# Per-block spill and reload of the third-layer activations, an unrolled prologue for the node batches, and a reweighted interleave of edge tiles with node work

A Trainium2 kernel in raw Bass, reviewed for correctness before it was run.

## The reference

~~~python
import numpy as np
import jax
import jax.numpy as jnp
def _softmax(x, axis=-1):
    return jax.nn.softmax(x, axis=axis)
def _gelu(x):
    return jax.nn.gelu(x, approximate=True)
def _silu(x):
    return jax.nn.silu(x)
def _sigmoid(x):
    return jax.nn.sigmoid(x)
def _layernorm(x, axis=-1, eps=1e-05):
    m = jnp.mean(x, axis=axis, keepdims=True)
    v = jnp.var(x, axis=axis, keepdims=True)
    return (x - m) / jnp.sqrt(v + eps)
def _scatter_add(tgt, idx, src, axis=0):
    return tgt.at[idx].add(src)
def _segment_sum(src, seg, n):
    return jax.ops.segment_sum(src, seg, n)
kernel_name = 'mk_gnn_preln_d4_gnn_r64_c60fce'
def setup_inputs(seed: int=0):
    np.random.seed(seed)
    _w = jnp.asarray
    def _rec_inputs():
        import jax
        import jax.numpy as jnp
        _gk = jax.random.key(seed)
        x = -0.0001006 + 1 * jax.random.normal(jax.random.fold_in(_gk, 1), (50000, 96), jnp.float32)
        src = jax.random.randint(jax.random.fold_in(_gk, 2), (12500,), 0, 50000, jnp.int32)
        dst = jnp.minimum((50000 * jax.random.uniform(jax.random.fold_in(_gk, 3), (12500,)) ** 2.0).astype(jnp.int32), 49999)
        _o = jnp.argsort(dst, stable=True)
        src = src[_o]
        dst = dst[_o]
        edge_attr_32 = 0.000196303 + 1.00016 * jax.random.normal(jax.random.fold_in(_gk, 12), (12500, 32), jnp.float32)
        edge_weight = jax.random.uniform(jax.random.fold_in(_gk, 14), (12500,), jnp.float32, 0.0, 0.999998)
        return (x, src, dst, edge_attr_32, edge_weight)
    x, src, dst, edge_attr_32, edge_weight = _rec_inputs()
    def _L0_gnn_setup():
        import jax, jax.numpy as jnp
        import numpy as np
        N = 50000
        E = 12500
        D = 96
        def gcn_conv(x, row, col, ew, W, b):
            n = x.shape[0]
            h = x @ W
            deg = jax.ops.segment_sum(ew, col, num_segments=n) + 1.0
            dinv = jnp.where(deg > 0, jax.lax.rsqrt(deg), 0.0)
            norm = dinv[row] * ew * dinv[col]
            agg = jax.ops.segment_sum(h[row] * norm[:, None], col, num_segments=n)
            agg = agg + h * (dinv * dinv)[:, None]
            return agg + b
        key = jax.random.key(seed)
        ks = jax.random.split(key, 8)
        x = jax.random.normal(ks[0], (N, D), dtype=jnp.float32)
        edge_index = jax.random.randint(ks[1], (2, E), 0, N, dtype=jnp.int32)
        edge_weight = jax.random.uniform(ks[2], (E,), dtype=jnp.float32)
        batch = jnp.zeros((N,), dtype=jnp.int32)
        s = 1.0 / np.sqrt(D)
        W1 = jax.random.normal(ks[3], (D, D), dtype=jnp.float32) * s
        b1 = jnp.zeros((D,), dtype=jnp.float32)
        W2 = jax.random.normal(ks[4], (D, D), dtype=jnp.float32) * s
        b2 = jnp.zeros((D,), dtype=jnp.float32)
        return {'x': x, 'edge_index': edge_index, 'edge_weight': edge_weight, 'batch': batch, 'W1': W1, 'b1': b1, 'W2': W2, 'b2': b2}
    _L0_gnn_all = _L0_gnn_setup()
    _L0_gnn_in = {k: v for k, v in _L0_gnn_all.items() if k in ('W1', 'b1', 'W2', 'b2')}
    del _L0_gnn_all
    def _L1_gnn_setup():
        import jax, jax.numpy as jnp
        import numpy as np
        N_NODES = 50000
        N_EDGES = 12500
        D_IN = 96
        D_HID = 96
        def _sage_conv(x, src, dst, Wl, b, Wr, n_nodes):
            msg = x[src]
            agg = jax.ops.segment_sum(msg, dst, num_segments=n_nodes)
            cnt = jax.ops.segment_sum(jnp.ones((src.shape[0],), x.dtype), dst, num_segments=n_nodes)
            agg = agg / jnp.maximum(cnt, 1.0)[:, None]
            return agg @ Wl.T + b + x @ Wr.T
        key = jax.random.key(seed)
        ks = jax.random.split(key, 8)
        x = jax.random.normal(ks[0], (N_NODES, D_IN), dtype=jnp.float32)
        edge_index = jax.random.randint(ks[1], (2, N_EDGES), 0, N_NODES, dtype=jnp.int64)
        s1 = 1.0 / np.sqrt(D_IN)
        s2 = 1.0 / np.sqrt(D_HID)
        W1l = jax.random.uniform(ks[2], (D_HID, D_IN), jnp.float32, -s1, s1)
        b1 = jax.random.uniform(ks[3], (D_HID,), jnp.float32, -s1, s1)
        W1r = jax.random.uniform(ks[4], (D_HID, D_IN), jnp.float32, -s1, s1)
        W2l = jax.random.uniform(ks[5], (D_HID, D_HID), jnp.float32, -s2, s2)
        b2 = jax.random.uniform(ks[6], (D_HID,), jnp.float32, -s2, s2)
        W2r = jax.random.uniform(ks[7], (D_HID, D_HID), jnp.float32, -s2, s2)
        return {'x': x, 'edge_index': edge_index, 'W1l': W1l, 'b1': b1, 'W1r': W1r, 'W2l': W2l, 'b2': b2, 'W2r': W2r}
    _L1_gnn_all = _L1_gnn_setup()
    _L1_gnn_in = {k: v for k, v in _L1_gnn_all.items() if k in ('W1l', 'b1', 'W1r', 'W2l', 'b2', 'W2r')}
    del _L1_gnn_all
    def _L2_gnn_setup():
        import jax, jax.numpy as jnp
        import numpy as np
        N, E = (50000, 12500)
        ND, ED = (96, 32)
        def _gelu(x):
            return jax.nn.gelu(x, approximate=False)
        key = jax.random.key(seed)
        ks = jax.random.split(key, 16)
        s = lambda fan_in: 1.0 / np.sqrt(fan_in)
        inp = {'x': jax.random.normal(ks[0], (N, ND), jnp.float32), 'edge_index': jax.random.randint(ks[1], (2, E), 0, N, jnp.int32), 'edge_attr': jax.random.normal(ks[2], (E, ED), jnp.float32), 'mW1': jax.random.uniform(ks[3], (ND + ED, ND), jnp.float32, -s(ND + ED), s(ND + ED)), 'mb1': jnp.zeros((ND,), jnp.float32), 'mW2': jax.random.uniform(ks[4], (ND, ND), jnp.float32, -s(ND), s(ND)), 'mb2': jnp.zeros((ND,), jnp.float32), 'gW1': jax.random.uniform(ks[5], (ND + ED, ND), jnp.float32, -s(ND + ED), s(ND + ED)), 'gb1': jnp.zeros((ND,), jnp.float32), 'gW2': jax.random.uniform(ks[6], (ND, 1), jnp.float32, -s(ND), s(ND)), 'gb2': jnp.zeros((1,), jnp.float32), 'uW1': jax.random.uniform(ks[7], (2 * ND, ND), jnp.float32, -s(2 * ND), s(2 * ND)), 'ub1': jnp.zeros((ND,), jnp.float32), 'uW2': jax.random.uniform(ks[8], (ND, ND), jnp.float32, -s(ND), s(ND)), 'ub2': jnp.zeros((ND,), jnp.float32), 'ln_g': jnp.ones((ND,), jnp.float32), 'ln_b': jnp.zeros((ND,), jnp.float32)}
        return inp
    _L2_gnn_all = _L2_gnn_setup()
    _L2_gnn_in = {k: v for k, v in _L2_gnn_all.items() if k in ('mW1', 'mb1', 'mW2', 'mb2', 'gW1', 'gb1', 'gW2', 'gb2', 'uW1', 'ub1', 'uW2', 'ub2', 'ln_g', 'ln_b')}
    del _L2_gnn_all
    def _L3_gnn_setup():
        import jax, jax.numpy as jnp
        import numpy as np
        K = 16
        ALPHA = 0.1
        key = jax.random.key(seed)
        k1, k2 = jax.random.split(key)
        N, E, D = (50000, 12500, 96)
        x = jax.random.normal(k1, (N, D), dtype=jnp.float32)
        edge_index = jax.random.randint(k2, (2, E), 0, N, dtype=jnp.int64)
        return {'x': x, 'edge_index': edge_index}
    _L3_gnn_all = _L3_gnn_setup()
    _L3_gnn_in = {k: v for k, v in _L3_gnn_all.items() if k in ()}
    del _L3_gnn_all
    return {'x': x, 'src': src, 'dst': dst, 'edge_attr_32': edge_attr_32, 'edge_weight': edge_weight, 'L0_gnn_W1': _L0_gnn_in['W1'], 'L0_gnn_b1': _L0_gnn_in['b1'], 'L0_gnn_W2': _L0_gnn_in['W2'], 'L0_gnn_b2': _L0_gnn_in['b2'], 'L1_gnn_W1l': _L1_gnn_in['W1l'], 'L1_gnn_b1': _L1_gnn_in['b1'], 'L1_gnn_W1r': _L1_gnn_in['W1r'], 'L1_gnn_W2l': _L1_gnn_in['W2l'], 'L1_gnn_b2': _L1_gnn_in['b2'], 'L1_gnn_W2r': _L1_gnn_in['W2r'], 'L2_gnn_mW1': _L2_gnn_in['mW1'], 'L2_gnn_mb1': _L2_gnn_in['mb1'], 'L2_gnn_mW2': _L2_gnn_in['mW2'], 'L2_gnn_mb2': _L2_gnn_in['mb2'], 'L2_gnn_gW1': _L2_gnn_in['gW1'], 'L2_gnn_gb1': _L2_gnn_in['gb1'], 'L2_gnn_gW2': _L2_gnn_in['gW2'], 'L2_gnn_gb2': _L2_gnn_in['gb2'], 'L2_gnn_uW1': _L2_gnn_in['uW1'], 'L2_gnn_ub1': _L2_gnn_in['ub1'], 'L2_gnn_uW2': _L2_gnn_in['uW2'], 'L2_gnn_ub2': _L2_gnn_in['ub2'], 'L2_gnn_ln_g': _L2_gnn_in['ln_g'], 'L2_gnn_ln_b': _L2_gnn_in['ln_b']}
def reference(x, src, dst, edge_attr_32, edge_weight, L0_gnn_W1, L0_gnn_b1, L0_gnn_W2, L0_gnn_b2, L1_gnn_W1l, L1_gnn_b1, L1_gnn_W1r, L1_gnn_W2l, L1_gnn_b2, L1_gnn_W2r, L2_gnn_mW1, L2_gnn_mb1, L2_gnn_mW2, L2_gnn_mb2, L2_gnn_gW1, L2_gnn_gb1, L2_gnn_gW2, L2_gnn_gb2, L2_gnn_uW1, L2_gnn_ub1, L2_gnn_uW2, L2_gnn_ub2, L2_gnn_ln_g, L2_gnn_ln_b):
    import jax
    import jax.numpy as jnp
    def _L0_gnn_ref(x, edge_index, edge_weight, batch, W1, b1, W2, b2):
        import jax, jax.numpy as jnp
        import numpy as np
        N = 50000
        E = 12500
        D = 96
        def gcn_conv(x, row, col, ew, W, b):
            n = x.shape[0]
            h = x @ W
            deg = jax.ops.segment_sum(ew, col, num_segments=n) + 1.0
            dinv = jnp.where(deg > 0, jax.lax.rsqrt(deg), 0.0)
            norm = dinv[row] * ew * dinv[col]
            agg = jax.ops.segment_sum(h[row] * norm[:, None], col, num_segments=n)
            agg = agg + h * (dinv * dinv)[:, None]
            return agg + b
        row, col = (edge_index[0], edge_index[1])
        h = jax.nn.relu(gcn_conv(x, row, col, edge_weight, W1, b1))
        h = jax.nn.relu(gcn_conv(h, row, col, edge_weight, W2, b2))
        return h
    def _L1_gnn_ref(x, edge_index, W1l, b1, W1r, W2l, b2, W2r):
        import jax, jax.numpy as jnp
        import numpy as np
        N_NODES = 50000
        N_EDGES = 12500
        D_IN = 96
        D_HID = 96
        def _sage_conv(x, src, dst, Wl, b, Wr, n_nodes):
            msg = x[src]
            agg = jax.ops.segment_sum(msg, dst, num_segments=n_nodes)
            cnt = jax.ops.segment_sum(jnp.ones((src.shape[0],), x.dtype), dst, num_segments=n_nodes)
            agg = agg / jnp.maximum(cnt, 1.0)[:, None]
            return agg @ Wl.T + b + x @ Wr.T
        src, dst = (edge_index[0], edge_index[1])
        n = x.shape[0]
        h = _sage_conv(x, src, dst, W1l, b1, W1r, n)
        h = jax.nn.elu(h)
        h = _sage_conv(h, src, dst, W2l, b2, W2r, n)
        return h
    def _L2_gnn_ref(x, edge_index, edge_attr, mW1, mb1, mW2, mb2, gW1, gb1, gW2, gb2, uW1, ub1, uW2, ub2, ln_g, ln_b):
        import jax, jax.numpy as jnp
        import numpy as np
        N, E = (50000, 12500)
        ND, ED = (96, 32)
        def _gelu(x):
            return jax.nn.gelu(x, approximate=False)
        src, dst = (edge_index[0], edge_index[1])
        edge_input = jnp.concatenate([x[src], edge_attr], axis=-1)
        messages = _gelu(edge_input @ mW1 + mb1) @ mW2 + mb2
        gates = jax.nn.sigmoid(_gelu(edge_input @ gW1 + gb1) @ gW2 + gb2)
        aggregated = jax.ops.segment_sum(messages * gates, dst, num_segments=x.shape[0])
        combined = jnp.concatenate([x, aggregated], axis=-1)
        update = _gelu(combined @ uW1 + ub1) @ uW2 + ub2
        h = x + update
        mu = jnp.mean(h, axis=-1, keepdims=True)
        var = jnp.mean(jnp.square(h - mu), axis=-1, keepdims=True)
        return (h - mu) * jax.lax.rsqrt(var + 1e-05) * ln_g + ln_b
    def _L3_gnn_ref(x, edge_index):
        import jax, jax.numpy as jnp
        import numpy as np
        K = 16
        ALPHA = 0.1
        N = x.shape[0]
        loop = jnp.arange(N, dtype=edge_index.dtype)
        row = jnp.concatenate([edge_index[0], loop])
        col = jnp.concatenate([edge_index[1], loop])
        deg = jax.ops.segment_sum(jnp.ones_like(col, dtype=x.dtype), col, num_segments=N)
        deg_inv_sqrt = jnp.where(deg > 0, jax.lax.rsqrt(jnp.maximum(deg, 1e-30)), 0.0)
        norm = (deg_inv_sqrt[row] * deg_inv_sqrt[col])[:, None]
        h = x
        for _ in range(K):
            h_neighbors = jax.ops.segment_sum(norm * h[row], col, num_segments=N)
            h = (1.0 - ALPHA) * h_neighbors + ALPHA * x
        return h
    edge_index = jnp.stack([src, dst])
    batch0 = jnp.zeros((50000,), jnp.int32)
    h = jnp.maximum(_layernorm(x, axis=-1), 0.0)
    x = x + _L0_gnn_ref(h, edge_index, edge_weight, batch0, L0_gnn_W1, L0_gnn_b1, L0_gnn_W2, L0_gnn_b2)
    h = jnp.maximum(_layernorm(x, axis=-1), 0.0)
    x = x + _L1_gnn_ref(h, edge_index, L1_gnn_W1l, L1_gnn_b1, L1_gnn_W1r, L1_gnn_W2l, L1_gnn_b2, L1_gnn_W2r)
    h = jnp.maximum(_layernorm(x, axis=-1), 0.0)
    x = x + _L2_gnn_ref(h, edge_index, edge_attr_32, L2_gnn_mW1, L2_gnn_mb1, L2_gnn_mW2, L2_gnn_mb2, L2_gnn_gW1, L2_gnn_gb1, L2_gnn_gW2, L2_gnn_gb2, L2_gnn_uW1, L2_gnn_ub1, L2_gnn_uW2, L2_gnn_ub2, L2_gnn_ln_g, L2_gnn_ln_b)
    h = jnp.maximum(_layernorm(x, axis=-1), 0.0)
    x = x + _L3_gnn_ref(h, edge_index)
    return x
_drawn_inputs = setup_inputs
def setup_inputs(seed=0):
    import zlib
    import numpy as np
    out = dict(_drawn_inputs(seed))
    spreads = {'L0_gnn_b1': (0.0, 0.1),
     'L0_gnn_b2': (0.0, 0.1),
     'L2_gnn_mb1': (0.0, 2.0),
     'L2_gnn_mb2': (0.0, 2.0),
     'L2_gnn_gb1': (0.0, 2.0),
     'L2_gnn_ub1': (0.0, 0.314),
     'L2_gnn_ub2': (0.0, 0.1),
     'L2_gnn_ln_g': (1.0, 0.2),
     'L2_gnn_ln_b': (0.0, 0.1)}
    factors = {'edge_attr_32': 8.0,
     'L2_gnn_mW1': 8.0,
     'L2_gnn_mW2': 8.0,
     'L2_gnn_gW1': 8.0,
     'L2_gnn_gW2': 8.0}
    for name, (base, spread) in spreads.items():
        noise = np.random.default_rng([zlib.crc32(name.encode()), seed]).standard_normal(out[name].shape)
        drawn = base * np.exp(spread * noise) if base else spread * noise
        out[name] = jnp.asarray(drawn.astype(out[name].dtype))
    for name, factor in factors.items():
        out[name] = (out[name] * factor).astype(out[name].dtype)
    return out
~~~

## The kernel before

This version passed the check below.

Parts that the change does not touch are left out, as marked.

~~~python
import concourse.bass as bass
from concourse import mybir
from contextlib import ExitStack
F32 = mybir.dt.float32
I32 = mybir.dt.int32
ALU = mybir.AluOpType
ACT = mybir.ActivationFunctionType
P = 125
F = 96
FE = 32
NN = 50000
NE = 12500
T = NE // P
KT = 20
CH = 4
NC = KT // CH
EB = T // KT
NB = NN // P // KT
SLOTS = 20
STEPS = 16
ALPHA = 0.1
EPS = 1e-5
FAR = float(1 << 20)
WN = ["W1", "W2", "WR1", "WL1", "WR2", "WL2", "MW1", "MW2", "GW1", "UA", "UB", "UW2"]
WC = {n: i * F for i, n in enumerate(WN)}
GW2 = len(WN) * F
BC = {n: GW2 + 1 + i for i, n in enumerate(["b1", "s1", "mb", "gb", "ub"])}
WCOLS = GW2 + 6
ED = ["src", "dst", "nxt", "prv"]
def gnn_kernel(nc, x, edges, ew, dst_rows, attr, wts, lnp, ident_in, place, out):
    ctx = ExitStack()
    with ctx:
        def sb(name, shape, dt=F32):
            return ctx.enter_context(nc.sbuf_tensor(name, shape, dt))
        def sem(name):
            return ctx.enter_context(nc.semaphore(name))
        def dram(name, shape):
            return nc.dram_tensor(name, shape, F32).ap()
        V, A, PE = nc.vector, nc.scalar, nc.tensor
        EQ = sb("EQ", [P, T, P])
        XD = sb("XD", [P, T, F])
        HD = sb("HD", [P, T, F])
        M = sb("M", [P, SLOTS, F + FE])
        LX = [sb(f"LX{i}", [P, KT, F]) for i in range(2)]
        LH = [sb(f"LH{i}", [P, KT, F]) for i in range(2)]
        R = M[:].rearrange("p s f -> p (s f)")[:, 0:KT * F].rearrange("p (k f) -> p k f", k=KT)
        HT = sb("HT", [F + 1, 3, CH * P])
        UT = sb("UT", [F + 1, 3, CH * P])
        TE = sb("TE", [128, 2, CH * P])
        TR = sb("TR", [F, 2, CH * P])
        W = sb("W", [128, WCOLS])
        LNG = sb("LNG", [P, 2 * F])
# ... lines 53 to 75 left out
        SB = 25
        def spread(b):
            return HD[:].rearrange("p t f -> p (t f)")[:, b % 3 * SB * P:(b % 3 + 1) * SB * P]
        PT = [ctx.enter_context(nc.psum_tensor(f"PT{i}", [128, 512], F32)) for i in range(2)]
        PA = [ctx.enter_context(nc.psum_tensor(f"PA{i}", [128, 512], F32)) for i in range(2)]
        PB = [ctx.enter_context(nc.psum_tensor(f"PB{i}", [128, 512], F32)) for i in range(2)]
        PS = [ctx.enter_context(nc.psum_tensor(f"PS{i}", [128, 512], F32)) for i in range(2)]
# ... lines 83 to 85 left out
        tabS = [t[NE:2 * NE, :].rearrange("(p t) f -> p t f", t=T) for t in tab]
        x3 = dram("x3", [NE, F]).rearrange("(p t) f -> p t f", t=T)
        xb = x.rearrange("(b p k) f -> b p k f", p=P, k=KT)
        ob = out.rearrange("(b p k) f -> b p k f", p=P, k=KT)
        s_const = sem("s_const")
        s_bc = [sem(f"s_bc{b}") for b in range(T // SB)]
# ... lines 92 to 100 left out
        s_xd = sem("s_xd")
        s_xl = [sem(f"s_xl{i}") for i in range(2)]
        s_hl = [sem(f"s_hl{i}") for i in range(2)]
        s_bn = sem("s_bn")
        s_ln = sem("s_ln")
        s_xb = sem("s_xb")
        s_norm = sem("s_norm")
        s_tp = sem("s_tp")
        s_tev = sem("s_tev")
        s_a = sem("s_a")
        s_aev = sem("s_aev")
        s_eh = sem("s_eh")
        s_elu = sem("s_elu")
        s_b = sem("s_b")
        s_bev = sem("s_bev")
        s_fin = sem("s_fin")
        s_row = sem("s_row")
        s_rst = sem("s_rst")
        s_m0 = [sem(f"s_m0{i}") for i in range(NC)]
        s_attr = [sem(f"s_attr{i}") for i in range(NC)]
        s_g = [sem(f"s_g{i}") for i in range(SLOTS)]
        s_turn = sem("s_turn")
        s_sc = sem("s_sc")
        s_msg = sem("s_msg")
        s_seg = sem("s_seg")
        s_agg = sem("s_agg")
        s_hd = sem("s_hd")
        s_gate = sem("s_gate")
        s_gu = sem("s_gu")
        s_tb = sem("s_tb")
        s_x3r = sem("s_x3r")
        s_x3 = sem("s_x3")
        s_res = sem("s_res")
        s_out = sem("s_out")
        block = ctx.enter_context(nc.Block())
        def lane_rows(view, b):
            return view[bass.ds(b, 1)].rearrange("o p k f -> (o p) k f")
        def w(name, k=F):
            return W[0:k, WC[name]:WC[name] + F]
        def bias(name):
            return W[0:F, BC[name]:BC[name] + 1]
        PRE = NB // 2 - STEPS // 2
        S_CHUNKS = EB * 3 * NC
        N_CHUNKS = PRE * 2 * 3 * NC
        S_ROWS = EB * 2 * NC
        S_NORM = EB * 5 * NC
        S_STAT, N_STAT = EB * 5, PRE * 2 * 5
        NORM_D = S_NORM + PRE * 10 * NC
        NORM_N = NORM_D + 5 * EB
        LN_OPS = 18
        class Count:
            def __init__(self):
                self.t = self.a = self.b = self.e = self.stat = self.norm = 0
                self.v = self.fin = self.row = self.xg0 = 0
        class Fixed:
            def __init__(self, reg, first, pair=0):
                self.reg, self.first, self.pair = reg, first, pair
            def __call__(self, per, base):
                return base if self.reg is None else self.reg * per + base
        A_D = S_CHUNKS + N_CHUNKS
        B_D = S_CHUNKS + S_ROWS + N_CHUNKS
        LAGS = {"g1": 0, "g2": 0, "s1": 0, "s2": 0, "l2": 3}
        STAGES = list(LAGS)
        DC = T // CH
        def plan():
# ... lines 166 to 168 left out
            for g in STAGES:
                lag = LAGS[g]
                last = 2 if g in ("g2", "s2") else 3
                for s in range(DC + lag + last + 1):
# ... lines 173 to 199 left out
                    if g == "l2" and msg < DC:
                        no[g, "tm", msg] = t
                        t += 1
            return no, used_t, used_a, t, a, b
        no, used_t, used_a, T_N, A_N, B_N = plan()
        def slots(g):
            lag, last = LAGS[g], 2 if g in ("g2", "s2") else 3
            ok = lambda c: c if 0 <= c < DC else None
            for s in range(DC + lag + last + 1):
                m = g == "l2"
                yield (ok(s - lag), ok(s - lag - 1), ok(s - lag - 2) if last == 3 else None, ok(s - lag - last),
                       ok(s) if m else None, ok(s - 1) if m else None, ok(s - 2) if m else None)
        NO_SLOT = (None,) * 7
        GATE = CH * F
        def slots_after(g):
            before = NO_SLOT
            for now in slots(g):
                yield now, before
                before = now
            yield NO_SLOT, before
        def b_end(kind, nl, b0, step, lane, i):
            hid = 2 if kind == "S" else 1
            n = [0, hid * nl, 2 * hid * nl][step] * NC
            return b0 + n + (lane * NC + i + 1) * (hid if step < 2 else 1)
        def ut_free(kind, nl, b0, step, lane, i):
            if i >= 3:
                return b_end(kind, nl, b0, step, lane, i - 3)
            q = step * nl + lane - 1
            return b0 - 2 + i if q < 0 else b_end(kind, nl, b0, q // nl, q % nl, i + 2)
        PAIRS = [[0, 1], [2, 3], [4]]
        def seg(rnd, t):
            return rnd * T + t
        N_SLOTS = 6 * (NC + 2)
        HALF, PAUSE = 28, 3
        LEAD, END, TAIL = 6, 38, 22
        def tiles_by(k):
            k = min(k, N_SLOTS - 1)
            if k < HALF + PAUSE:
                return min(T, LEAD + (T - LEAD) * (k + 1) // HALF)
            return T + (T - END - TAIL) * (k + 1 - HALF - PAUSE) // (N_SLOTS - HALF - PAUSE)
        @block.sync
        def _(sp):
            sp.dma_start(W[:], wts).then_inc(s_const, 16)
            sp.dma_start(ident[:], ident_in).then_inc(s_const, 16)
            sp.dma_start(plc[:], place).then_inc(s_const, 16)
            sp.dma_start(ei[:], edges.rearrange("j p t -> p j t")).then_inc(s_const, 16)
            sp.dma_start(dg[:], ew).then_inc(s_const, 16)
            sp.dma_start(LNG[:], lnp.partition_broadcast(P)).then_inc(s_const, 16)
            for b in range(T // SB):
                if b >= 3:
                    sp.wait_ge(s_eq, b - 2)
                sp.dma_start(spread(b).bitcast(I32),
                             dst_rows[b * SB * P:(b + 1) * SB * P].partition_broadcast(P)).then_inc(s_bc[b], 16)
            sp.wait_ge(s_zero, 1)
            nm = nmap.rearrange("(p k) j -> p (k j)", p=P)
            for k in range(2):
                sp.dma_start(nm[:, k * 400:(k + 1) * 400], LH[0][:, 0:5, :].rearrange("p k f -> p (k f)")[:, 0:400])\
                    .then_inc(s_mapz, 16)
            def s_store(k, b, lane):
                sp.dma_start(tabS[k][:, b * KT:(b + 1) * KT, :], LH[lane][:]).then_inc(s_hl[lane], 16)
            norm = fin = row = 0
            for pair in PAIRS:
                n0 = norm
                for step in range(3):
                    for lane, b in enumerate(pair):
                        base = n0 + (step * len(pair) + lane) * NC
                        sp.wait_ge(s_norm, base + NC)
                        s_store([0, 2, 4][step], b, lane)
                        if step < 2:
                            row += 1
                            sp.wait_ge(s_row, row)
                            sp.dma_start(tabS[[1, 3][step]][:, b * KT:(b + 1) * KT, :], R).then_inc(s_rst, 16)
                for lane, b in enumerate(pair):
                    base = n0 + (4 * len(pair) + lane) * NC
                    sp.wait_ge(s_norm, base + NC)
                    s_store(5, b, lane)
                    s_store(6, b, lane)
                norm = n0 + 5 * len(pair) * NC
            def n_load(lane, b, fin):
                sp.wait_ge(s_fin, fin)
                sp.dma_start(LX[lane][:], lane_rows(xb, b)).then_inc(s_xl[lane], 16)
            def n_store(lane, b, fin):
                sp.wait_ge(s_fin, fin)
                sp.dma_start(lane_rows(ob, b), LH[lane][:]).then_inc(s_hl[lane], 16)
            sp.wait_ge(s_fin, EB)
            with sp.Fori(0, PRE) as r:
                for lane in range(2):
                    n_load(lane, r * 2 + (NB - 2 * PRE + lane), r * 2 + (EB - 1 + lane))
                for lane in range(2):
                    n_store(lane, r * 2 + (NB - 2 * PRE + lane), r * 2 + (EB + lane + 1))
            sp.wait_ge(s_hl[0], 16 * (5 * 3 + PRE))
            sp.wait_ge(s_hl[1], 16 * (5 * 2 + PRE))
            sp.wait_ge(s_rst, 16 * 2 * EB)
            def first_messages(c):
                k = c % NC * CH
                if c >= NC:
                    sp.wait_ge(s_seg, seg(1, (c - NC + 1) * CH))
                sp.dma_start(M[:, k:k + CH, 0:F], tabS[0][:, c * CH:(c + 1) * CH, :]).then_inc(s_m0[c % NC], 16)
            for c in range(2 * NC):
                first_messages(c)
            for k in range(1, 5):
                for b in range(EB):
                    if k in (1, 3):
                        sp.wait_ge(s_hd, (k // 2) * EB + b + 1)
                    else:
                        sp.wait_ge(s_norm, NORM_D + (k // 2) * EB + b + 1)
                    sp.dma_start(tabD[k][:, b * KT:(b + 1) * KT, :], HD[:, b * KT:(b + 1) * KT, :])\
                        .then_inc(s_tb, 16)
                    if k == 1 and b + 2 < EB:
                        for c in range((b + 2) * NC, (b + 3) * NC):
                            first_messages(c)
            for c in range(DC):
                k = c % NC * CH
                sp.wait_ge(s_seg, seg(5, (c - NC + 1) * CH))
                sp.dma_start(M[:, k:k + CH, F:F + FE], attr[:, c * CH:(c + 1) * CH, :]).then_inc(s_attr[c % NC], 16)
            for b in range(EB):
                sp.wait_ge(s_hd, 2 * EB + b + 1)
                sp.dma_start(tabD[5][:, b * KT:(b + 1) * KT, :], HD[:, b * KT:(b + 1) * KT, :])\
                    .then_inc(s_tb, 16)
            sp.wait_ge(s_x3r, 1)
            sp.dma_start(x3, XD[:]).then_inc(s_x3, 16)
            sp.wait_ge(s_tp, T_N)
            for lane in range(2):
                n_load(lane, lane, EB + 2 * PRE)
            with sp.Fori(0, STEPS // 2) as r:
                for i in range(2):
                    for b in range(EB):
                        if (i, b) == (1, EB - 1):
                            for lane in range(2):
                                n_store(lane, r * 2 + lane, r * 2 + (EB + 2 * PRE + lane + 1))
                                sp.dma_start(LX[lane][:], lane_rows(xb, r * 2 + (2 + lane)))\
                                    .then_inc(s_xl[lane], 16)
                        sp.wait_ge(s_hd, r * (2 * EB) + (3 * EB + i * EB + b + 1))
                        sp.dma_start(tabD[6 - i][:, b * KT:(b + 1) * KT, :], HD[:, b * KT:(b + 1) * KT, :])\
                            .then_inc(s_tb, 16)
            sp.wait_ge(s_seg, seg(6 + STEPS, 0))
            sp.wait_ge(s_hd, (3 + STEPS) * EB)
            sp.wait_ge(s_tb, 16 * (5 + STEPS) * EB)
            sp.dma_start(XD[:], x3).then_inc(s_x3, 16)
            sp.wait_ge(s_x3, 32)
            for lane in range(2):
                sp.wait_ge(s_xl[lane], 16 * (NB // 2 + 1))
                sp.wait_ge(s_hl[lane], 16 * (5 * (3 - lane) + NB // 2))
            sp.wait_ge(s_out, 16 * T)
        @block.gpsimd
        def _(gp):
            gp.wait_ge(s_const, 96)
            def source_rows(pair):
                for lane, b in enumerate(pair):
                    if b >= 2:
                        gp.wait_ge(s_fin, b - 1)
                    for k in range(KT):
                        t = b * KT + k
                        gp.indirect_dma_start(LX[lane][:, k, :], None, x,
                                              bass.IndirectOffsetOnAxis(ei[:, 0, t:t + 1], 0))\
                            .then_inc(s_xg[lane], 16)
            def source_map(t0, t1):
                for t in range(t0, t1):
                    gp.indirect_dma_start(mg[:, t, :], None, nmap,
                                          bass.IndirectOffsetOnAxis(ei[:, 0, t:t + 1], 0))\
                        .then_inc(s_mapg, 16)
            source_rows(PAIRS[0])
            for t in range(T):
                gp.indirect_dma_start(XD[:, t, :], None, x,
                                      bass.IndirectOffsetOnAxis(ei[:, 1, t:t + 1], 0)).then_inc(s_xd, 16)
            gp.wait_ge(s_deg, 1)
            gp.wait_ge(s_mapz, 32)
            for t in range(T):
# ... lines 368 to 375 left out
            def gather(table, rnd, reg=None, between=None):
                for t in range(T):
                    if t % CH == 0:
# ... lines 379 to 381 left out
                        gp.wait_ge(s_seg, n if reg is None else reg * (2 * T) + n)
                        gp.sem_inc(s_turn, 1)
                    gp.indirect_dma_start(M[:, t % SLOTS, 0:F], None, table,
                                          bass.IndirectOffsetOnAxis(sidx[:, t:t + 1], 0))\
                        .then_inc(s_g[t % SLOTS], 16)
            def add_ln_b(lane, r, n0):
                gp.wait_ge(s_norm, r * (10 * NC) + (n0 + (4 + lane + 1) * NC))
                nc.gpsimd.tensor_tensor(LX[lane][:], LX[lane][:],
                                        LNG[:, F:2 * F].unsqueeze(1).broadcast_to([P, KT, F]),
                                        ALU.add).then_inc(s_xb, 1)
            def finish(lane, r, n0):
                gp.wait_ge(s_norm, r * (10 * NC) + (n0 + (8 + lane + 1) * NC))
                nc.gpsimd.tensor_tensor(LH[lane][:], LX[lane][:], LH[lane][:], ALU.add).then_inc(s_fin, 1)
            with gp.Fori(0, PRE) as r:
                for lane in range(2):
                    add_ln_b(lane, r, S_NORM)
# ... lines 398 to 404 left out
            for lane in range(2):
                k = tiles_by((3 + lane) * (NC + 2) + NC - 1 + 3)
                place_n[-(-(k + 4) // CH) * CH] = lane
            with gp.Fori(0, STEPS // 2) as r:
                for i in range(2):
                    gp.wait_ge(s_tb, r * (2 * 16 * EB) + 16 * EB * (5 + i))
                    gp.sem_inc(s_turn, 1)
                    def node_sums(t):
                        if i * T + t in place_n:
# ... lines 414 to 424 left out
        def landed(g, t):
            return 16 * (g * (T // SLOTS) + t // SLOTS + 1)
        @block.scalar
        def _(act):
# ... lines 429 to 434 left out
            def steps(r0, kind, lanes, batch):
                t0, a0, st0, f0 = c.t, c.a, c.stat, c.fin
                nl = len(lanes)
                for step in range(3):
                    for lane in lanes:
                        q = step * nl + lane
                        X, H = LX[lane], LH[lane]
                        if step < 2:
                            act.wait_ge(s_ln, r0(LN_OPS * 5 * nl, LN_OPS * (st0 + q + 1)))
                            if kind == "S" and (batch[lane] >= 2 or step > 0):
                                act.wait_ge(s_hl[lane], 16 * (5 * (batch[lane] // 2) + step))
                            if kind == "N" and step == 0:
                                act.wait_ge(s_hl[lane], r0(16, 16 * (5 * (3 - lane) + r0.pair)))
                        for i in range(NC + 2):
                            if i < NC and step < 2:
# ... lines 450 to 462 left out
                for j, func in ((3, ACT.Identity), (4, ACT.Relu)):
                    for lane in lanes:
                        st = j * nl + lane
                        act.wait_ge(s_ln, r0(LN_OPS * 5 * nl, LN_OPS * (st0 + st + 1)))
                        src = LH[lane] if j == 3 else LX[lane]
                        for i in range(NC):
                            norm(src, LH[lane], i, func, (st0 + st) % 2)
            def a_evac(n, func, bname, r0, per, e, eper, free):
                act.wait_ge(s_a, r0(per, n + 1))
# ... lines 472 to 487 left out
            for i, pair in enumerate(PAIRS):
# ... lines 489 to 493 left out
                c.stat += 5 * len(pair)
            with act.Fori(0, PRE) as r:
                steps(Fixed(r, False), "N", range(2), None)
            c.t += N_CHUNKS
            c.a += N_CHUNKS
            c.e += PRE * 2 * NC
            c.stat += N_STAT
            one = Fixed(None, False)
            def d_norm(b, func=ACT.Relu, X=XD):
                n = c.stat - S_STAT - N_STAT
                act.wait_ge(s_ln, LN_OPS * (c.stat + 1))
# ... lines 505 to 570 left out
            c.t, c.a, c.b = T_N, A_N, B_N
            with act.Fori(0, STEPS // 2) as r:
                steps(Fixed(r, False, PRE), "N", range(2), None)
        @block.tensor
        def _(pe):
# ... lines 576 to 582 left out
            for t in range(T):
                segsum(0, t, dg[:, t, :], 2)
            def trans(n, r0, per, rows, width=F):
                if not (r0.first and n < 2):
                    pe.wait_ge(s_tev, r0(per, n - 1))
                for k in range(CH):
                    last = PE.transpose(PT[n % 2][0:width, k * P:(k + 1) * P], rows(k), ident[:])
                last.then_inc(s_tp, 1)
            def rows_out(n, r0, per, parts, cols=F):
# ... lines 592 to 597 left out
                last.then_inc(s_b, 1)
                return last
            def steps(r0, kind, lanes, sums=None):
                nl = len(lanes)
# ... lines 602 to 608 left out
                for step in range(3):
                    for lane in lanes:
                        q = step * nl + lane
                        st = c.norm + q * NC
                        for i in range(NC + 2):
                            k_ = q * (NC + 2) + i
                            if i < NC:
                                pe.wait_ge(s_norm, r0(5 * nl * NC, st + i + 1))
                                trans(c.t + q * NC + i, r0, per, lambda k: LH[lane][:, i * CH + k, :])
                            between(k_, 1)
                            if 1 <= i <= NC:
# ... lines 620 to 647 left out
            for i, pair in enumerate(PAIRS):
# ... lines 649 to 653 left out
                c.norm += 5 * NC * nl
            with pe.Fori(0, PRE) as r:
                steps(Fixed(r, False), "N", range(2))
            c.b += N_CHUNKS - 6 * NC
            c.e += PRE * 2 * NC
            one = Fixed(None, False)
            def d_t(g, kind, ch):
# ... lines 661 to 668 left out
                else:
                    pe.wait_ge(s_agg, STAGES.index(g) * DC + ch + 1)
                    trans(no[g, kind, ch], one, 0, lambda k: LX[b % 2][:, i * CH + k, :])
            def d_a(n, parts):
                pe.wait_ge(s_aev, n - 1)
# ... lines 674 to 677 left out
            def ring(buf, n, h):
                return lambda k: buf[0:h, n % 3, k * P:(k + 1) * P]
            for g in STAGES:
                if g in ("s1", "l2"):
# ... lines 682 to 737 left out
            c.e += DC
            with pe.Fori(0, STEPS // 2) as r:
                summed = 0
                def sums(n):
# ... lines 742 to 748 left out
        def _(dve):
# ... lines 750 to 807 left out
            def elu(e, u, r0, eper, uper, free):
# ... lines 809 to 812 left out
                else:
                    dve.wait_ge(s_b, r0(uper, free))
                V.tensor_scalar(TE[0:F, e % 2, :], TE[0:F, e % 2, :], 1.0, -1.0, ALU.min, ALU.add)\
                    .then_inc(s_eh, 1)
                dve.wait_ge(s_eh, r0(eper, e + 1))
                V.tensor_tensor(UT[0:F, u % 3, :], TE[0:F, e % 2, :], TR[:, e % 2, :], ALU.add).then_inc(s_elu, 1)
            def pb(n, cols=F):
                return PB[n % 2][0:P, 0:CH * cols].rearrange("p (k f) -> p k f", k=CH)
            def affine(X, H, shift, beat=None):
                gb = [LNG[:, j * F:(j + 1) * F].unsqueeze(1).broadcast_to([P, KT, F]) for j in range(2)]
# ... lines 823 to 835 left out
            V.memset(HT[F:F + 1, :, :], 1.0)
            V.memset(LH[0][:, 0:5, :], 0.0).then_inc(s_zero, 1)
            V.memset(UT[F:F + 1, :, :], 1.0).then_inc(s_init, 1)
            dve.wait_ge(s_const, 96)
# ... lines 840 to 885 left out
            def b_use(n, r0, per, kind, X, H, i, to=None):
# ... lines 887 to 898 left out
                op.then_inc(s_bev, 1)
                return op
            def steps(r0, kind, lanes, batch, row0, sums=None):
                nl = len(lanes)
# ... lines 903 to 911 left out
                def norm3(lane, beat=None):
                    X, H, slot = LX[lane], LH[lane], (c.stat + 2 * nl + lane) % 2
                    if kind == "S":
                        dve.wait_ge(s_hl[lane], 16 * (5 * (batch[lane] // 2) + 2))
                    dve.wait_ge(s_ln, r0(lnper * LN_OPS, LN_OPS * (c.stat + 2 * nl + lane + 1)))
                    for k in range(KT):
# ... lines 918 to 926 left out
                for lane in lanes:
                    if kind == "S":
                        dve.wait_ge(s_xg[lane], 16 * KT * (batch[lane] // 2 + 1))
                    else:
                        dve.wait_ge(s_xl[lane], r0(16, 16 * (r0.pair + 1)))
                    for i in range(NC):
                        other = (0, c.stat) if lane == 1 else None
                        bn_chunk(LX[lane], lane, i, r0, lnper, other, 4 * i if i < 4 else 16, 4 if i < 4 else 2)
                        if sums is not None and lane == 1:
                            sums(LEAD * (i + 1) // NC)
                    if nl == 1:
                        ln_rest(0, 0)
                for step in range(3):
                    for lane in lanes:
                        q = step * nl + lane
                        X, H = LX[lane], LH[lane]
# ... lines 943 to 946 left out
                        if kind == "S" and step == 2:
                            dve.wait_ge(s_hl[lane], 16 * (5 * (batch[lane] // 2) + 3))
                        for i in range(NC + 1):
                            k_ = q * (NC + 2) + i
# ... lines 951 to 956 left out
                            if i == 0 and nl == 2 and step == 0 and lane == 0:
                                ln_rest(1, 1, 0, LEAD, n0)
                            if i >= 1:
                                if hidden:
# ... lines 961 to 984 left out
                def end_beat(n):
                    nonlocal end
                    end += n
                    if sums is not None:
                        sums(2 * T - TAIL - END + min(end, END))
                if nl == 2:
                    ln_rest(7, 1, 0, 2 * T - TAIL - END, 2 * T - TAIL - END + 4)
                    end = 4
                for lane in lanes:
                    X, H = LX[lane], LH[lane]
# ... lines 995 to 1002 left out
                    if lane == nl - 1:
                        ln_rest(4 * nl + lane, lane, 0, 2 * T - TAIL - 4, 2 * T - TAIL)
                if kind == "S":
                    for lane in lanes:
                        dve.wait_ge(s_norm, c.norm + (4 * nl + lane + 1) * NC)
                        dve.sem_inc(s_fin, 1)
                c.b = b
                return row
            row = 0
            for i, pair in enumerate(PAIRS):
# ... lines 1013 to 1018 left out
                if i == 1:
                    dve.wait_ge(s_mapg, 16 * T)
                    has, own = ef[:, 3, :], ef[:, 2, :]
                    V.tensor_scalar(has, mg[:, :, 0], 1.0, None, ALU.min)
                    V.tensor_scalar(own, slot1, -1.0, -float(NE), ALU.mult, ALU.add)
                    dve.drain()
# ... lines 1025 to 1034 left out
                    V.tensor_copy(sidx[:], own).then_inc(s_slot, 1)
            with dve.Fori(0, PRE) as r:
                steps(Fixed(r, False), "N", range(2), None, 0)
            c.b += N_CHUNKS - 6 * NC
            c.a += N_CHUNKS
            c.e += PRE * 2 * NC
            c.stat += N_STAT
            one = Fixed(None, False)
            LN_D = S_STAT + N_STAT
# ... lines 1044 to 1053 left out
            def conv_tile(g, t):
# ... lines 1055 to 1061 left out
                def leave(t):
                    src, dest = PS[t % 2][0:P, 0:F], LX[t // KT % 2][:, t % KT, :]
                    if outscale is None:
                        op = V.tensor_copy(dest, src)
# ... lines 1066 to 1087 left out
            for b in range(EB):
                d_ln(XD, b)
            dve.wait_ge(s_norm, NORM_D + EB)
            CONV = {
# ... lines 1092 to 1097 left out
            for g in STAGES:
                for (seg_c, *_), (_, _, a_c, b_c, _, _, bm) in slots_after(g):
# ... lines 1100 to 1106 left out
                        dve.drain()
                        for k in range(CH):
                            last = V.tensor_scalar(M[:, k0 + k, 0:F], pb(n)[:, k, :], gate[:, k0 + k:k0 + k + 1],
                                                   None, ALU.mult)
                        last.then_inc(s_bev, 1)
                        dve.drain().then_inc(s_gu, 1)
                    seg_tile(0)
                    if b_c is not None:
                        b, i = b_c // NC, b_c % NC
                        rows = slice(b * KT, (b + 1) * KT)
                        b_use(no[g, "b", b_c], one, 0, {"g1": "row", "g2": "relu", "s1": "row", "s2": "add",
                                                        "l2": "hid"}[g], XD[:, rows, :], HD[:, rows, :], i,
                              HD[:, rows, :])
                        if i == NC - 1 and g in ("g1", "s1"):
                            dve.drain().then_inc(s_hd, 1)
                    seg_tile(1)
                    if g == "s1" and a_c is not None:
                        elu(c.e + a_c, no[g, "a", a_c], one, 0, 0, None)
                    seg_tile(2)
                    if b_c is not None and i == NC - 1:
                        if g in ("g2", "s2"):
                            dve.drain()
                            d_ln(XD, b)
                        elif g == "l2":
                            if b >= 1:
                                dve.wait_ge(s_norm, NORM_D + 3 * EB + 2 * (b - 1) + 1)
                                prev = slice((b - 1) * KT, b * KT)
                                affine(XD[:, prev, :], HD[:, prev, :], True)
                                d_ln(XD, b - 1)
                            else:
                                dve.drain()
                            d_ln(HD, b)
                    seg_tile(3)
            dve.wait_ge(s_norm, NORM_D + 5 * EB - 1)
            prev = slice((EB - 1) * KT, EB * KT)
            affine(XD[:, prev, :], HD[:, prev, :], True)
            d_ln(XD, EB - 1)
            dve.wait_ge(s_norm, NORM_D + 5 * EB)
            for b in range(EB):
                hs = HD[:, b * KT:(b + 1) * KT, :]
                V.tensor_tensor(hs, hs, dw[:, 1, b * KT:(b + 1) * KT].unsqueeze(2).broadcast_to([P, KT, F]), ALU.mult)\
                    .then_inc(s_hd, 1)
            dve.drain().then_inc(s_x3r, 1)
            dve.wait_ge(s_x3, 16)
            V.tensor_scalar(XD[:], HD[:], ALPHA, None, ALU.mult)
            dve.drain()
            c.a, c.b, c.norm = A_N, B_N, NORM_N
            c.e += DC
            with dve.Fori(0, STEPS // 2) as r:
                summed = 0
                def appnp_tile(i, t):
                    def own(t):
                        dve.wait_ge(s_g[t % SLOTS], r * (2 * 16 * (T // SLOTS)) + landed(4 + i, t))
                        V.scalar_tensor_tensor(out=M[:, t % SLOTS, 0:F], in0=HD[:, t, :], scalar=rep[:, t:t + 1],
                                               in1=M[:, t % SLOTS, 0:F], op0=ALU.mult, op1=ALU.add)
                    def leave(t):
                        op = V.scalar_tensor_tensor(out=HD[:, t, :], in0=PS[t % 2][0:P, 0:F], scalar=asc[:, t:t + 1],
                                                    in1=XD[:, t, :], op0=ALU.mult, op1=ALU.add)
                        if t % KT == KT - 1:
                            op.then_inc(s_hd, 1)
                    m = M[:, t % SLOTS, 0:F]
                    if t == 0:
                        own(0)
                    if t + 1 < T:
                        own(t + 1)
                    if t == 0:
                        dve.drain()
                        V.tensor_scalar(m, m, 1.0, None, ALU.mult).then_inc(s_msg, 1)
                    else:
                        dve.wait_ge(s_seg, r * (2 * T) + seg(6 + i, t))
                        V.scalar_tensor_tensor(out=m, in0=PS[(t - 1) % 2][0:P, 0:F], scalar=carry[:, t:t + 1], in1=m,
                                               op0=ALU.mult, op1=ALU.add).then_inc(s_msg, 1)
                        leave(t - 1)
                    if t == T - 1:
                        dve.wait_ge(s_seg, r * (2 * T) + (seg(6 + i, t) + 1))
                        leave(t)
                def sums(n):
                    nonlocal summed
                    for u in range(summed, n):
                        appnp_tile(u // T, u % T)
                    summed = max(n, summed)
                steps(Fixed(r, False, PRE), "N", range(2), None, 0, sums)
                sums(2 * T)
            dve.wait_ge(s_x3, 32)
            for t in range(T):
                last = V.scalar_tensor_tensor(out=HD[:, t, :], in0=HD[:, t, :], scalar=sqd[:, t:t + 1], in1=XD[:, t, :],
                                              op0=ALU.mult, op1=ALU.add)
                if t % KT == KT - 1:
                    last.then_inc(s_res, 1)
def kernel(**inputs):
    import numpy as np
    import concourse.bacc as bacc
    from concourse.bass_utils import run_bass_kernel_spmd as run
    a = {k: np.asarray(v) for k, v in inputs.items()}
    def tiles(v):
        v = v.reshape((T, P) + v.shape[1:]).copy()
        v[1::2] = v[1::2, ::-1]
        return np.ascontiguousarray(np.swapaxes(v, 0, 1))
    src, dst = a["src"], a["dst"]
    no = np.full(1, -1, dst.dtype)
    nxt, prv = np.concatenate([dst[1:], no]), np.concatenate([no, dst[:-1]])
    wts = np.zeros((128, WCOLS), np.float32)
    def put(name, m, b=None):
        wts[0:m.shape[0], WC[name]:WC[name] + F] = m
        if b is not None:
            wts[F, WC[name]:WC[name] + F] = b
    put("W1", a["L0_gnn_W1"])
    put("W2", a["L0_gnn_W2"], a["L0_gnn_b2"])
    put("WR1", a["L1_gnn_W1r"].T)
    put("WL1", a["L1_gnn_W1l"].T)
    put("WR2", a["L1_gnn_W2r"].T, a["L1_gnn_b2"])
    put("WL2", a["L1_gnn_W2l"].T)
    put("MW1", a["L2_gnn_mW1"])
    put("MW2", a["L2_gnn_mW2"], a["L2_gnn_mb2"])
# ... lines 1221 to 1244 left out
    args = [nc.dram_tensor(f"in_{k}", v.shape, mybir.dt.from_np(v.dtype), kind="ExternalInput").ap()
            for k, v in arrays.items()]
    args.append(nc.dram_tensor("out", (NN, F), F32, kind="ExternalOutput").ap())
    gnn_kernel(nc, *args)
    r = run(nc, [{f"in_{k}": v for k, v in arrays.items()}], core_ids=[0])
    return r.results[0]["out"]
~~~

## The change

The change hides more DMA time behind compute. The third-layer state `XD` now goes to DRAM in five blocks, each once the vector engine has finished it, and comes back in five blocks with a semaphore each, so the final combination starts on the first block. The prologue over node batches is unrolled on the sync queue, so each lane reloads as soon as its own batch is finished. The interleave table `tiles_by` gets per-slot weights, so APPNP tiles go where the node pipeline leaves room.

~~~diff
--- before.py
+++ after.py
@@ -129,8 +129,9 @@
         s_gu = sem("s_gu")
         s_tb = sem("s_tb")
         s_x3r = sem("s_x3r")
         s_x3 = sem("s_x3")
+        s_x3l = [sem(f"s_x3l{b}") for b in range(EB)]
         s_res = sem("s_res")
         s_out = sem("s_out")
         block = ctx.enter_context(nc.Block())
         def lane_rows(view, b):
@@ -229,15 +230,16 @@
         PAIRS = [[0, 1], [2, 3], [4]]
         def seg(rnd, t):
             return rnd * T + t
         N_SLOTS = 6 * (NC + 2)
-        HALF, PAUSE = 28, 3
-        LEAD, END, TAIL = 6, 38, 22
+        HALF, PAUSE = 31, 2
+        LEAD, END, TAIL = 6, 40, 22
+        SHARE = [(6, 6, 3)[k % (NC + 2)] if k % (NC + 2) < 3 else 10 for k in range(N_SLOTS)]
         def tiles_by(k):
             k = min(k, N_SLOTS - 1)
             if k < HALF + PAUSE:
-                return min(T, LEAD + (T - LEAD) * (k + 1) // HALF)
-            return T + (T - END - TAIL) * (k + 1 - HALF - PAUSE) // (N_SLOTS - HALF - PAUSE)
+                return LEAD + (T - LEAD) * sum(SHARE[:min(k + 1, HALF)]) // sum(SHARE[:HALF])
+            return T + (T - END - TAIL) * sum(SHARE[HALF + PAUSE:k + 1]) // sum(SHARE[HALF + PAUSE:])
         @block.sync
         def _(sp):
             sp.dma_start(W[:], wts).then_inc(s_const, 16)
             sp.dma_start(ident[:], ident_in).then_inc(s_const, 16)
@@ -276,18 +278,20 @@
                     s_store(6, b, lane)
                 norm = n0 + 5 * len(pair) * NC
             def n_load(lane, b, fin):
                 sp.wait_ge(s_fin, fin)
-                sp.dma_start(LX[lane][:], lane_rows(xb, b)).then_inc(s_xl[lane], 16)
+                sp.dma_start(LX[lane][:], xb[b]).then_inc(s_xl[lane], 16)
             def n_store(lane, b, fin):
                 sp.wait_ge(s_fin, fin)
-                sp.dma_start(lane_rows(ob, b), LH[lane][:]).then_inc(s_hl[lane], 16)
-            sp.wait_ge(s_fin, EB)
-            with sp.Fori(0, PRE) as r:
+                rows = ob[b] if isinstance(b, int) else lane_rows(ob, b)
+                sp.dma_start(rows, LH[lane][:]).then_inc(s_hl[lane], 16)
+            for lane in range(2):
+                n_load(lane, NB - 2 * PRE + lane, EB - 1 + lane)
+            for r in range(PRE):
                 for lane in range(2):
-                    n_load(lane, r * 2 + (NB - 2 * PRE + lane), r * 2 + (EB - 1 + lane))
-                for lane in range(2):
-                    n_store(lane, r * 2 + (NB - 2 * PRE + lane), r * 2 + (EB + lane + 1))
+                    n_store(lane, NB - 2 * PRE + 2 * r + lane, EB + 2 * r + lane + 1)
+                    if r + 1 < PRE:
+                        n_load(lane, NB - 2 * PRE + 2 * r + 2 + lane, EB + 2 * r + lane + 1)
             sp.wait_ge(s_hl[0], 16 * (5 * 3 + PRE))
             sp.wait_ge(s_hl[1], 16 * (5 * 2 + PRE))
             sp.wait_ge(s_rst, 16 * 2 * EB)
             def first_messages(c):
@@ -312,13 +316,14 @@
                 k = c % NC * CH
                 sp.wait_ge(s_seg, seg(5, (c - NC + 1) * CH))
                 sp.dma_start(M[:, k:k + CH, F:F + FE], attr[:, c * CH:(c + 1) * CH, :]).then_inc(s_attr[c % NC], 16)
             for b in range(EB):
+                sp.wait_ge(s_x3r, b + 1)
+                sp.dma_start(x3[:, b * KT:(b + 1) * KT, :], XD[:, b * KT:(b + 1) * KT, :]).then_inc(s_x3, 16)
+            for b in range(EB):
                 sp.wait_ge(s_hd, 2 * EB + b + 1)
                 sp.dma_start(tabD[5][:, b * KT:(b + 1) * KT, :], HD[:, b * KT:(b + 1) * KT, :])\
                     .then_inc(s_tb, 16)
-            sp.wait_ge(s_x3r, 1)
-            sp.dma_start(x3, XD[:]).then_inc(s_x3, 16)
             sp.wait_ge(s_tp, T_N)
             for lane in range(2):
                 n_load(lane, lane, EB + 2 * PRE)
             with sp.Fori(0, STEPS // 2) as r:
@@ -334,10 +339,12 @@
                             .then_inc(s_tb, 16)
             sp.wait_ge(s_seg, seg(6 + STEPS, 0))
             sp.wait_ge(s_hd, (3 + STEPS) * EB)
             sp.wait_ge(s_tb, 16 * (5 + STEPS) * EB)
-            sp.dma_start(XD[:], x3).then_inc(s_x3, 16)
-            sp.wait_ge(s_x3, 32)
+            for b in range(EB):
+                sp.dma_start(XD[:, b * KT:(b + 1) * KT, :], x3[:, b * KT:(b + 1) * KT, :]).then_inc(s_x3l[b], 16)
+            for b in range(EB):
+                sp.wait_ge(s_x3l[b], 16)
             for lane in range(2):
                 sp.wait_ge(s_xl[lane], 16 * (NB // 2 + 1))
                 sp.wait_ge(s_hl[lane], 16 * (5 * (3 - lane) + NB // 2))
             sp.wait_ge(s_out, 16 * T)
@@ -1131,24 +1138,25 @@
                             if b >= 1:
                                 dve.wait_ge(s_norm, NORM_D + 3 * EB + 2 * (b - 1) + 1)
                                 prev = slice((b - 1) * KT, b * KT)
                                 affine(XD[:, prev, :], HD[:, prev, :], True)
+                                dve.sem_inc(s_x3r, 1)
                                 d_ln(XD, b - 1)
                             else:
                                 dve.drain()
                             d_ln(HD, b)
                     seg_tile(3)
             dve.wait_ge(s_norm, NORM_D + 5 * EB - 1)
             prev = slice((EB - 1) * KT, EB * KT)
             affine(XD[:, prev, :], HD[:, prev, :], True)
+            dve.sem_inc(s_x3r, 1)
             d_ln(XD, EB - 1)
             dve.wait_ge(s_norm, NORM_D + 5 * EB)
             for b in range(EB):
                 hs = HD[:, b * KT:(b + 1) * KT, :]
                 V.tensor_tensor(hs, hs, dw[:, 1, b * KT:(b + 1) * KT].unsqueeze(2).broadcast_to([P, KT, F]), ALU.mult)\
                     .then_inc(s_hd, 1)
-            dve.drain().then_inc(s_x3r, 1)
-            dve.wait_ge(s_x3, 16)
+            dve.wait_ge(s_x3, 16 * EB)
             V.tensor_scalar(XD[:], HD[:], ALPHA, None, ALU.mult)
             dve.drain()
             c.a, c.b, c.norm = A_N, B_N, NORM_N
             c.e += DC
@@ -1186,10 +1194,11 @@
                         appnp_tile(u // T, u % T)
                     summed = max(n, summed)
                 steps(Fixed(r, False, PRE), "N", range(2), None, 0, sums)
                 sums(2 * T)
-            dve.wait_ge(s_x3, 32)
             for t in range(T):
+                if t % KT == 0:
+                    dve.wait_ge(s_x3l[t // KT], 16)
                 last = V.scalar_tensor_tensor(out=HD[:, t, :], in0=HD[:, t, :], scalar=sqd[:, t:t + 1], in1=XD[:, t, :],
                                               op0=ALU.mult, op1=ALU.add)
                 if t % KT == KT - 1:
                     last.then_inc(s_res, 1)
~~~

## The check

The check is the build for the chip, then a run in the instruction-level simulator with its race detector on. The run must end, and the outputs must be finite and agree with the reference within bounds. The ways it can end:

A. it passes
B. a data race: two accesses to the same memory (SBUF, PSUM or DRAM) that nothing orders, a PSUM bank conflict among them
C. a semaphore race: a wait that different increments can meet, or an increment or clear that is not ordered with a wait and can change what the wait sees
D. deadlock or hang: instructions wait on each other for ever, whether the build finds the cycle, the simulator stops, or the run times out
E. NaN or inf turns up in an output or on the way
F. wrong values: finite, but they differ from the reference by more than the check allows
G. a read of memory that was never written or still holds another tile's data, or an access out of bounds
H. the build refuses the kernel: no space, an operand or instruction that the hardware rules do not allow, or a check of the builder such as low-precision accumulation
I. the chip stops the program with an error

## The review, before the run

**Tail of the l2 stage, Vector engine (least trusted).** The old order was five in-place multiplies on `HD`, then `dve.drain().then_inc(s_x3r, 1)`, `dve.wait_ge(s_x3, 16)` and `V.tensor_scalar(XD[:], HD[:], ALPHA, None, ALU.mult)`. That drain published `XD`. It also separated the writes of `HD` from the read of all of `HD`.

The new code removes the drain. Only `dve.wait_ge(s_x3, 16 * EB)` stands between the multiplies and the read. Does that wait imply the multiplies?
- `s_x3` reaches 80 through five stores, each gated by `s_x3r >= b + 1`.
- `s_x3r` is raised after each `affine`, ahead of all the multiplies.
- On the sync queue these stores now precede the waits on `s_hd` (`2 * EB + b + 1`).

So 80 can be reached before any multiply completes. The multiplies do raise `s_hd`, but the Vector engine never waits on it here. Block 4's write of `HD[:, 80:100, :]` and the `tensor_scalar` read of the same bytes are adjacent Vector instructions with no drain or completion wait between them.

The Trainium skill's VectorE page says program order and the automatic pipeline flush do not make a same-engine read-after-write safe. The kernel follows that rule elsewhere. `elu` waits on its own `s_eh`, and `appnp_tile` drains at `t == 0` even with `own(1)` in between. The read reaches row 80 late, so values may well come out right, but a race detector should report it.

**x3 store.** Each store reads only block `b` of `XD`. After `affine` on that block, `XD` is only read until the `ALPHA` write, which waits for all five stores. `dve.sem_inc(s_x3r, 1)` needs `affine` to end drained. Its body is hidden, but `d_ln(XD, b - 1)` follows directly, while other `d_ln` calls on fresh data have an explicit drain, so it very likely does. The sync queue cannot block the l2 stage, since all `attr` loads precede these stores.

**x3 reload.** The sync queue waits for `s_hd` and `s_tb` totals before any block load. The DRAM write is ordered through the Vector wait on `s_x3` and the later `s_hd`. Each `s_x3l[b]` gets one DMA of 16 and is waited at 16. Safe.

**Unrolled prologue.** `PRE` is 2 and the batches are 16 to 19. Dropping `sp.wait_ge(s_fin, EB)` leaves lane 0 waiting for `s_fin >= 4`, although edge batch 4 uses `LX[0]`. The preceding sync wait for `s_norm` at 25·NC covers the last ACT read of `LX[0]`, so the load is still ordered. Round 1 loads wait for 6 and 7, the `finish` of their own lane. Loads per lane are 2 + 1 + 8 = 11, matching `NB // 2 + 1`; stores still total 10. `xb[b]` always receives an integer, and `n_store` keeps `lane_rows` for the register case.

**Interleave.** Sums of `SHARE` are 235 over the first 31 slots and 75 from slot 33. `tiles_by(30)` is 100, slots 31 and 32 pause, and `tiles_by(41)` is 138 = 200 − 40 − 22, where the end beats begin. Placements become 96 + 4 → 100 for lane 0 and 113 + 4 → 120 for lane 1. They are distinct. Tile 100 is first needed at slot 33 and tile 120 at slot 38, both beyond the slots from which the placements are computed (28 and 35). Slots now hold up to six tiles; the visible Vector `sums` does not care. The hidden PE `between` leaves a small deadlock risk.

**Space, numerics.** Five more semaphores, no new buffers, same arithmetic.

Chances: A 0.12, B 0.75, C 0.03, D 0.05, E 0.01, F 0.02, G 0.01, H 0.01, I 0.00
Forecast: B

## The result

The version failed with a data race.

~~~text
RaceCondition: Single-core race (core 0)
READ(HD) without proper synchronization with prior op WRITE(HD) which is DVE instruction #5013, but this READ is only synchronized with DVE instructions through #5012.
Prior Instruction I-23942 : DVE TensorTensor wait:S[s_norm]>=250 out=[dt.float32@HD_set:[[9600, 125], [1, 1920]]] in=[dt.float32@HD_set:[[9600, 125], [1, 1920]], dt.float32@dw_set+100:[[200, 125], [1, 20], [0, 96]]] op=AluOpType.mult  update:S[s_hd]++1
Current Instruction I-23948 : DVE TensorScalarPtr wait:S[s_x3]>=80 out=[dt.float32@XD_set:[[9600, 125], [1, 9600]]] in=[dt.float32@HD_set:[[9600, 125], [1, 9600]], 0.1] op0=AluOpType.mult reverse0=False op1=AluOpType.bypass reverse1=False apply_transpose=False is_tensor_scalar_addr=False is_scalar_tensor_tensor=False is_tensor_tensor_scan=False negate_second_output=False 
~~~

## The repair

A later version passed the same check. Against the failing version:

~~~diff
--- before.py
+++ after.py
@@ -1149,18 +1149,19 @@
             prev = slice((EB - 1) * KT, EB * KT)
             affine(XD[:, prev, :], HD[:, prev, :], True)
             dve.sem_inc(s_x3r, 1)
             d_ln(XD, EB - 1)
             dve.wait_ge(s_norm, NORM_D + 5 * EB)
             for b in range(EB):
                 hs = HD[:, b * KT:(b + 1) * KT, :]
                 V.tensor_tensor(hs, hs, dw[:, 1, b * KT:(b + 1) * KT].unsqueeze(2).broadcast_to([P, KT, F]), ALU.mult)\
                     .then_inc(s_hd, 1)
+            dve.drain()
             dve.wait_ge(s_x3, 16 * EB)
             V.tensor_scalar(XD[:], HD[:], ALPHA, None, ALU.mult)
             dve.drain()
             c.a, c.b, c.norm = A_N, B_N, NORM_N
             c.e += DC
             with dve.Fori(0, STEPS // 2) as r:
                 summed = 0
                 def appnp_tile(i, t):
                     def own(t):
~~~

## Why

**The fault.** Five Vector instructions multiply `HD` in place, block by block, through `V.tensor_tensor(hs, hs, ..., ALU.mult)`, each with `.then_inc(s_hd, 1)`. Then come `dve.wait_ge(s_x3, 16 * EB)` and `V.tensor_scalar(XD[:], HD[:], ALPHA, None, ALU.mult)`, which reads all of `HD`. After the change nothing makes that read wait for the multiplies to finish.

The old code ordered the two in more than one way:
- `dve.drain().then_inc(s_x3r, 1)` stood after the multiplies and emptied the engine.
- The single store waited for `s_x3r >= 1`, which that drain raised, so `s_x3 >= 16` also implied that the multiplies were done.

The change moves the increment to `dve.sem_inc(s_x3r, 1)` after each `affine`, before the multiplies. The drain that carried the old increment disappears with it. The new wait counts five stores: 16 · 5 = 80, as the message prints (`S[s_x3]>=80`). Each store needs only `s_x3r >= b + 1`, and all five of those increments come before the first multiply. On the sync queue the stores also stand before the waits on `s_hd`. So `s_x3` can reach 80 with no multiply completed. The multiplies' own `s_hd` increments do not help, because the Vector engine does not wait on `s_hd` there.

**The message.** The prior instruction waits for `s_norm >= 250`. `NORM_D` is 125 + 100 = 225, and `NORM_D + 5 * EB` is 250, the wait just before the loop. Its `HD` pattern has no offset, and its `dw_set+100` is `dw[:, 1, 0:20]`. It is therefore the multiply for `b = 0`. The current instruction reads 9600 elements per partition, the whole of `HD`, and writes `XD` with factor 0.1, which is the `ALPHA` line. The read is known to follow Vector instruction #5012 but not #5013. So not even the first multiply is covered.

Coverage through #5012 fits the wait on `s_norm`, which the scalar engine raises after work that itself waited for the layer-norm statistics. The body of `d_ln` is not printed, so which instruction #5012 is stays open.

**The repair.** It adds one line, `dve.drain()`, between the loop and `dve.wait_ge(s_x3, 16 * EB)`. The Trainium skill's PSUM page says a drain waits for the engine to go fully idle, so every multiply has completed before the read is issued. This restores the ordering that the old drain gave and is a cure, not a way to quiet the check. It needs no increment, because `s_x3r` is now raised per block.

Nothing else differs between the failing and the passing version. The per-block store and reload, the unrolled prologue and the `SHARE` table stay as they were, so none of them fails this check.

A wait on the multiplies' own count, `dve.wait_ge(s_hd, 3 * EB)`, should order the read too (not run).

**What is not settled.** The simulator stopped at the race, so no output of the failing version was compared. Whether its values would have been wrong is not known.

## On a chip

The hazard class is real: the Trainium skill's VectorE page reports stale reads on trn2 between consecutive Vector instructions with no semaphore between them, and says one intervening Vector instruction removed them. Only block 4's multiply directly precedes the read here, and the flat read reaches those rows well after it starts, so nothing shown tells whether any stale value would have been read.

## The review in hindsight

The review was right on cause and letter. The deciding step was asking what the remaining wait implies: "`s_x3r` is raised after each `affine`, ahead of all the multiplies", and hence "80 can be reached before any multiply completes". It also checked that the Vector engine never waits on `s_hd` there.

One difference from the tool: after that general statement it named only "Block 4's write of `HD[:, 80:100, :]`", the write adjacent to the read and itself uncovered, as the pair with the read. The tool reported the multiply for `b = 0`, since all five were uncovered. The review's own step about 80 already covered all five blocks.

The passing repair adds only the drain, which bears out its verdict that the reload and the prologue are ordered, as far as this check goes. The "small deadlock risk" it left in the hidden PE `between` did not show.

## What to carry to other kernels

When an increment moves to an earlier point, list everything that the old instruction ordered, not only the buffer the semaphore is named for. Here the drain that published `XD` also separated the writes of `HD` from the next read of `HD`. For each wait that remains, follow its increments back and check that they cannot come before the write in question has completed. Two instructions on the Vector engine are not ordered for a read after a write by program order alone; keep a drain or a completion wait between them.
